# Ordering of the Pool engine's low-part subtraction in stage A against the Pool work around it

A Trainium2 kernel in raw Bass, reviewed for correctness before it was run.

## The reference

~~~python
import numpy as np
import jax
import jax.numpy as jnp
def _softmax(x, axis=-1):
    return jax.nn.softmax(x, axis=axis)
def _gelu(x):
    return jax.nn.gelu(x, approximate=True)
def _silu(x):
    return jax.nn.silu(x)
def _sigmoid(x):
    return jax.nn.sigmoid(x)
def _layernorm(x, axis=-1, eps=1e-05):
    m = jnp.mean(x, axis=axis, keepdims=True)
    v = jnp.var(x, axis=axis, keepdims=True)
    return (x - m) / jnp.sqrt(v + eps)
def _scatter_add(tgt, idx, src, axis=0):
    return tgt.at[idx].add(src)
def _segment_sum(src, seg, n):
    return jax.ops.segment_sum(src, seg, n)
kernel_name = 'mk_sandwich_d1_jaxref_r4_06d1b7'
def setup_inputs(seed: int=0):
    np.random.seed(seed)
    _w = jnp.asarray
    def _L0_attn_setup():
        import jax, jax.numpy as jnp
        import numpy as np
        D_MODEL = 256
        D_STATE = 16
        D_CONV = 4
        EXPAND = 2
        D_INNER = D_MODEL * EXPAND
        B = 1
        L = 512
        key = jax.random.key(seed)
        ks = jax.random.split(key, 8)
        s = lambda k, shape, scale: jax.random.normal(k, shape, dtype=jnp.float32) * scale
        return {'x': jax.random.normal(ks[0], (B, L, D_MODEL), dtype=jnp.float32), 'in_proj_w': s(ks[1], (D_INNER * 2, D_MODEL), D_MODEL ** (-0.5)), 'conv_w': s(ks[2], (D_INNER, 1, D_CONV), D_CONV ** (-0.5)), 'conv_b': jnp.zeros((D_INNER,), jnp.float32), 'x_proj_w': s(ks[3], (2 * D_STATE + 1, D_INNER), D_INNER ** (-0.5)), 'dt_proj_w': s(ks[4], (D_INNER, 1), 1.0), 'dt_proj_b': jnp.zeros((D_INNER,), jnp.float32), 'A_log': jnp.log(jnp.broadcast_to(jnp.arange(1, D_STATE + 1, dtype=jnp.float32), (D_INNER, D_STATE))), 'D': jnp.ones((D_INNER,), jnp.float32), 'out_proj_w': s(ks[5], (D_MODEL, D_INNER), D_INNER ** (-0.5))}
    _L0_attn_in = _L0_attn_setup()
    def _L0_ffn_setup():
        import jax, jax.numpy as jnp
        import numpy as np
        D, H, P, E, K, F = (256, 16, 64, 8, 2, 1024)
        B, S = (2, 512)
        NROT = 32
        BASE = 10000.0
        EPS = 1e-05
        def _ln(x, g, b):
            m = jnp.mean(x, -1, keepdims=True)
            v = jnp.mean(jnp.square(x - m), -1, keepdims=True)
            return (x - m) * jax.lax.rsqrt(v + EPS) * g + b
        def _rope(x):
            xr, xp = (x[..., :NROT], x[..., NROT:])
            half = NROT // 2
            inv = BASE ** (-jnp.arange(half, dtype=jnp.float32) / half)
            ang = jnp.arange(x.shape[2], dtype=jnp.float32)[:, None] * inv[None, :]
            cos, sin = (jnp.cos(ang), jnp.sin(ang))
            x1, x2 = (xr[..., :half], xr[..., half:])
            xr = jnp.concatenate([x1 * cos - x2 * sin, x1 * sin + x2 * cos], -1)
            return jnp.concatenate([xr, xp], -1)
        def _gate(x, Wsel):
            s = jax.nn.sigmoid(jnp.einsum('bsd,hed->bhse', x, Wsel))
            _, idx = jax.lax.top_k(s, K)
            mask = jax.nn.one_hot(idx, E, dtype=s.dtype).sum(-2)
            return s * mask
        def _moe_attn(x, Wq, Wk, Wv, Wo, Wsel_v, Wsel_o):
            q = _rope(jnp.einsum('bsd,hdp->bhsp', x, Wq))
            k = _rope(jnp.einsum('bsd,hdp->bhsp', x, Wk))
            gv = _gate(x, Wsel_v)
            v = jnp.einsum('bsd,bhse,hedp->bhsp', x, gv, Wv)
            att = jax.nn.softmax(jnp.einsum('bhsp,bhtp->bhst', q, k) / np.sqrt(P), axis=-1)
            o = jnp.einsum('bhst,bhtp->bhsp', att, v)
            go = _gate(x, Wsel_o)
            return jnp.einsum('bhsp,bhse,hepd->bsd', o, go, Wo)
        key = jax.random.key(seed)
        ks = jax.random.split(key, 10)
        f = lambda k, sh: jax.random.normal(k, sh, jnp.float32) * 0.02
        return dict(src=jax.random.normal(ks[0], (B, S, D), jnp.float32), Wq=f(ks[1], (H, D, P)), Wk=f(ks[2], (H, D, P)), Wv=f(ks[3], (H, E, D, P)), Wo=f(ks[4], (H, E, P, D)), Wsel_v=f(ks[5], (H, E, D)), Wsel_o=f(ks[6], (H, E, D)), ln1_g=jnp.ones(D, jnp.float32), ln1_b=jnp.zeros(D, jnp.float32), ln2_g=jnp.ones(D, jnp.float32), ln2_b=jnp.zeros(D, jnp.float32), W1=f(ks[7], (D, F)), b1=jnp.zeros(F, jnp.float32), W2=f(ks[8], (F, D)), b2=jnp.zeros(D, jnp.float32))
    _L0_ffn_in = _L0_ffn_setup()
    _d = {'L0_attn_x': _L0_attn_in['x'], 'L0_attn_in_proj_w': _L0_attn_in['in_proj_w'], 'L0_attn_conv_w': _L0_attn_in['conv_w'], 'L0_attn_conv_b': _L0_attn_in['conv_b'], 'L0_attn_x_proj_w': _L0_attn_in['x_proj_w'], 'L0_attn_dt_proj_w': _L0_attn_in['dt_proj_w'], 'L0_attn_dt_proj_b': _L0_attn_in['dt_proj_b'], 'L0_attn_A_log': _L0_attn_in['A_log'], 'L0_attn_D': _L0_attn_in['D'], 'L0_attn_out_proj_w': _L0_attn_in['out_proj_w'], 'L0_ffn_Wq': _L0_ffn_in['Wq'], 'L0_ffn_Wk': _L0_ffn_in['Wk'], 'L0_ffn_Wv': _L0_ffn_in['Wv'], 'L0_ffn_Wo': _L0_ffn_in['Wo'], 'L0_ffn_Wsel_v': _L0_ffn_in['Wsel_v'], 'L0_ffn_Wsel_o': _L0_ffn_in['Wsel_o'], 'L0_ffn_ln1_g': _L0_ffn_in['ln1_g'], 'L0_ffn_ln1_b': _L0_ffn_in['ln1_b'], 'L0_ffn_ln2_g': _L0_ffn_in['ln2_g'], 'L0_ffn_ln2_b': _L0_ffn_in['ln2_b'], 'L0_ffn_W1': _L0_ffn_in['W1'], 'L0_ffn_b1': _L0_ffn_in['b1'], 'L0_ffn_W2': _L0_ffn_in['W2'], 'L0_ffn_b2': _L0_ffn_in['b2']}
    _x0 = _d['L0_attn_x']
    _d['L0_attn_x'] = jax.random.normal(jax.random.fold_in(jax.random.key(seed), 1), (8, 512, 256), dtype=_x0.dtype)
    del _x0
    return _d
def reference(L0_attn_x, L0_attn_in_proj_w, L0_attn_conv_w, L0_attn_conv_b, L0_attn_x_proj_w, L0_attn_dt_proj_w, L0_attn_dt_proj_b, L0_attn_A_log, L0_attn_D, L0_attn_out_proj_w, L0_ffn_Wq, L0_ffn_Wk, L0_ffn_Wv, L0_ffn_Wo, L0_ffn_Wsel_v, L0_ffn_Wsel_o, L0_ffn_ln1_g, L0_ffn_ln1_b, L0_ffn_ln2_g, L0_ffn_ln2_b, L0_ffn_W1, L0_ffn_b1, L0_ffn_W2, L0_ffn_b2):
    def _L0_attn_ref(x, in_proj_w, conv_w, conv_b, x_proj_w, dt_proj_w, dt_proj_b, A_log, D, out_proj_w):
        import jax, jax.numpy as jnp
        import numpy as np
        D_MODEL = 256
        D_STATE = 16
        D_CONV = 4
        EXPAND = 2
        D_INNER = D_MODEL * EXPAND
        B = 1
        L = 512
        Bb = x.shape[0]
        xz = x @ in_proj_w.T
        x_ssm, z = jnp.split(xz, 2, axis=-1)
        xt = jnp.swapaxes(x_ssm, 1, 2)
        xc = jax.lax.conv_general_dilated(xt, conv_w, window_strides=(1,), padding=[(D_CONV - 1, 0)], feature_group_count=D_INNER, dimension_numbers=('NCH', 'OIH', 'NCH'))
        xc = xc + conv_b[None, :, None]
        xc = jax.nn.silu(jnp.swapaxes(xc, 1, 2))
        A = -jnp.exp(A_log)
        xp = xc @ x_proj_w.T
        dt_r = xp[..., :1]
        Bv = xp[..., 1:1 + D_STATE]
        Cv = xp[..., 1 + D_STATE:]
        dt = jax.nn.softplus(dt_r @ dt_proj_w.T + dt_proj_b)
        dA = jnp.exp(dt[..., None] * A)
        dBx = dt[..., None] * Bv[:, :, None, :] * xc[..., None]
        def step(h, inps):
            dA_t, dBx_t, C_t = inps
            h = dA_t * h + dBx_t
            y = jnp.einsum('bdn,bn->bd', h, C_t)
            return (h, y)
        h0 = jnp.zeros((Bb, D_INNER, D_STATE), x.dtype)
        _, ys = jax.lax.scan(step, h0, (jnp.swapaxes(dA, 0, 1), jnp.swapaxes(dBx, 0, 1), jnp.swapaxes(Cv, 0, 1)))
        y = jnp.swapaxes(ys, 0, 1) + xc * D
        return y * jax.nn.silu(z) @ out_proj_w.T
    def _L0_ffn_ref(src, Wq, Wk, Wv, Wo, Wsel_v, Wsel_o, ln1_g, ln1_b, ln2_g, ln2_b, W1, b1, W2, b2):
        import jax, jax.numpy as jnp
        import numpy as np
        D, H, P, E, K, F = (256, 16, 64, 8, 2, 1024)
        B, S = (2, 512)
        NROT = 32
        BASE = 10000.0
        EPS = 1e-05
        def _ln(x, g, b):
            m = jnp.mean(x, -1, keepdims=True)
            v = jnp.mean(jnp.square(x - m), -1, keepdims=True)
            return (x - m) * jax.lax.rsqrt(v + EPS) * g + b
        def _rope(x):
            xr, xp = (x[..., :NROT], x[..., NROT:])
            half = NROT // 2
            inv = BASE ** (-jnp.arange(half, dtype=jnp.float32) / half)
            ang = jnp.arange(x.shape[2], dtype=jnp.float32)[:, None] * inv[None, :]
            cos, sin = (jnp.cos(ang), jnp.sin(ang))
            x1, x2 = (xr[..., :half], xr[..., half:])
            xr = jnp.concatenate([x1 * cos - x2 * sin, x1 * sin + x2 * cos], -1)
            return jnp.concatenate([xr, xp], -1)
        def _gate(x, Wsel):
            s = jax.nn.sigmoid(jnp.einsum('bsd,hed->bhse', x, Wsel))
            _, idx = jax.lax.top_k(s, K)
            mask = jax.nn.one_hot(idx, E, dtype=s.dtype).sum(-2)
            return s * mask
        def _moe_attn(x, Wq, Wk, Wv, Wo, Wsel_v, Wsel_o):
            q = _rope(jnp.einsum('bsd,hdp->bhsp', x, Wq))
            k = _rope(jnp.einsum('bsd,hdp->bhsp', x, Wk))
            gv = _gate(x, Wsel_v)
            v = jnp.einsum('bsd,bhse,hedp->bhsp', x, gv, Wv)
            att = jax.nn.softmax(jnp.einsum('bhsp,bhtp->bhst', q, k) / np.sqrt(P), axis=-1)
            o = jnp.einsum('bhst,bhtp->bhsp', att, v)
            go = _gate(x, Wsel_o)
            return jnp.einsum('bhsp,bhse,hepd->bsd', o, go, Wo)
        src2 = _moe_attn(src, Wq, Wk, Wv, Wo, Wsel_v, Wsel_o)
        src = src + src2
        src = _ln(src, ln1_g, ln1_b)
        src2 = jax.nn.relu(src @ W1 + b1) @ W2 + b2
        src = src + src2
        return _ln(src, ln2_g, ln2_b)
    x = L0_attn_x
    x = x + _layernorm(_L0_attn_ref(_layernorm(x, axis=-1), L0_attn_in_proj_w, L0_attn_conv_w, L0_attn_conv_b, L0_attn_x_proj_w, L0_attn_dt_proj_w, L0_attn_dt_proj_b, L0_attn_A_log, L0_attn_D, L0_attn_out_proj_w), axis=-1)
    x = x + _layernorm(_L0_ffn_ref(_layernorm(x, axis=-1), L0_ffn_Wq, L0_ffn_Wk, L0_ffn_Wv, L0_ffn_Wo, L0_ffn_Wsel_v, L0_ffn_Wsel_o, L0_ffn_ln1_g, L0_ffn_ln1_b, L0_ffn_ln2_g, L0_ffn_ln2_b, L0_ffn_W1, L0_ffn_b1, L0_ffn_W2, L0_ffn_b2), axis=-1)
    return x
_drawn_inputs = setup_inputs
def setup_inputs(seed=0):
    import zlib
    import numpy as np
    out = dict(_drawn_inputs(seed))
    spreads = {'L0_attn_conv_b': (0.0, 0.1),
     'L0_attn_dt_proj_b': (0.0, 0.1),
     'L0_attn_D': (1.0, 0.2),
     'L0_ffn_ln1_g': (1.0, 0.2),
     'L0_ffn_ln1_b': (0.0, 0.1),
     'L0_ffn_ln2_g': (1.0, 0.2),
     'L0_ffn_ln2_b': (0.0, 0.1),
     'L0_ffn_b1': (0.0, 0.487),
     'L0_ffn_b2': (0.0, 0.1)}
    factors = {'L0_ffn_Wq': 8.0,
     'L0_ffn_Wk': 8.0,
     'L0_ffn_Wv': 8.0,
     'L0_ffn_Wo': 8.0,
     'L0_ffn_Wsel_v': 8.0,
     'L0_ffn_Wsel_o': 8.0}
    for name, (base, spread) in spreads.items():
        noise = np.random.default_rng([zlib.crc32(name.encode()), seed]).standard_normal(out[name].shape)
        drawn = base * np.exp(spread * noise) if base else spread * noise
        out[name] = jnp.asarray(drawn.astype(out[name].dtype))
    for name, factor in factors.items():
        out[name] = (out[name] * factor).astype(out[name].dtype)
    return out
~~~

## The kernel before

This version failed with a data race:

~~~text
RaceCondition: Serialization hazard (Pool instruction with Q7 core 4 reading SBUF partitions 64-79 then Pool instruction with Q7 core 0 reading SBUF partitions 64-79): the earlier instruction is Pool instruction #40 and engine Pool is only synchronized with Pool instructions through #36 when the current instruction issues; two Q7 cores both reading, or both writing, the same 16 SBUF partitions at the same time can corrupt data and hang the Pool engine (seen on trn2 hardware). Make the Pool engine wait for the earlier instruction's completion before it issues the current one.
Earlier instruction:
I-355 :  PL TensorTensor wait:S[scan_done]>=26 out=[dt.float32@state1_set:[[1024, 128], [1, 1024]]] in=[dt.float32@state1_set:[[1024, 128], [1, 1024]], dt.float32@c_rows_set+4608:[[8192, 128], [0, 2], [1, 512]]] op=AluOpType.mult  update:S[hc_done]++1
Current instruction:
I-357 :  PL TensorTensor wait:S[xp_done]>=4 out=[dt.float32r@xp_parts1_set+32768:[[512, 33], [1, 512]]] in=[dt.float32@xp_set+32768:[[512, 33], [1, 512]], dt.float32@xp_parts1_set+32768:[[512, 33], [1, 512]]] op=AluOpType.subtract  update:S[xp_low_done]++1
~~~

Parts that the change does not touch are left out, as marked.

~~~python
from contextlib import ExitStack
import numpy as np
import concourse.bass as bass
from concourse import mybir
F32, F32R = mybir.dt.float32, mybir.dt.float32r
ALU = mybir.AluOpType
ACT = mybir.ActivationFunctionType
AX = mybir.AxisListType
P = 128
NB, S, D = 8, 512, 256
TT = S // P
KD = D // P
DI = 512
CB = DI // P
NS = 16
TAPS = 4
XP = 2 * NS + 1
H, E, HP, F = 16, 8, 64, 1024
PAIRS = H // 2
EP = E // 2
FB = F // P
NROT, BASE = 32, 10000.0
EPS = 1e-5
G = 2 * H * E
GP = G // PAIRS
BLOCKS = 2 * EP
LOW_ROW = P // 2
XPP = LOW_ROW + XP
Q_SCALE = HP ** -0.5
CREDIT = 1
class Norm:
    def __init__(self, ctx, nc, name, eps):
        sem = lambda what: ctx.enter_context(nc.semaphore(f"{name}_{what}"))
        buf = lambda what, n: ctx.enter_context(nc.sbuf_tensor(f"{name}_{what}b", [P, n], F32))
# ... lines 35 to 41 left out
    COMBINE = 6
# ... lines 43 to 46 left out
    def statistics(self, dve, i, rows):
# ... lines 48 to 56 left out
        dve.scalar_tensor_tensor(self.apart[:, :], self.apart[:, :], D / 4.0, self.apart[:, :],
                                 ALU.mult, ALU.mult).then_inc(done, 1)
        dve.tensor_scalar(self.avg[:, :], self.avg[:, :], 0.5, None, ALU.mult).then_inc(done, 1)
        dve.wait_ge(done, at + 4)
        dve.tensor_tensor(self.var[:, :], self.spread[:, :], self.apart[:, :], ALU.add).then_inc(done, 1)
# ... lines 62 to 84 left out
def stage_a(nc, d, const):
    with ExitStack() as ctx:
        def sb(name, shape, dtype=F32):
            return ctx.enter_context(nc.sbuf_tensor(name, shape, dtype))
        def sem(name):
            return ctx.enter_context(nc.semaphore(name))
        ps = ctx.enter_context(nc.psum_tensor("ps_a", [P, 8, S], F32))
        ident = const["ident"]
        HALF = CB // 2
        SLOTS = 2 * NS
        RING, GROUP = 4, 4
        Y_BANK, DBX_BANK, B_BANK = 0, 2, 4
        EVEN, ODD = (6, 7), (7, 6)
        FIRST_BANK = dict(xnT=(6, 7), x=(0, 1, 2, 3), conv=(4, 5, 6, 7), xp=(0,), dt=(1, 2, 3, 0))
        w_in = sb("w_in", [P, KD, 2 * DI])
        w_xp = sb("w_xp", [P, CB, XPP])
        w_dt = sb("w_dt", [XPP + 1, DI])
        w_out = sb("w_out", [P, CB, D])
        w_sel = sb("w_sel", [P, KD, G])
        conv_w = sb("conv_w", [P, CB, TAPS])
        conv_b = sb("conv_b", [P, CB])
        conv_diag = sb("conv_diag", [P, CB * TAPS, P])
        pick = sb("pick", [XPP, XP], F32R)
        d_skip = sb("d_skip", [P, CB])
        a_log = sb("a_log", [P, CB * NS])
        a_exp = sb("a_exp", [P, CB * NS])
        a_neg = sb("a_neg", [P, CB, NS])
        ones = sb("ones", [P, 1])
        eps = sb("eps_a", [P, 1])
        x_in = sb("x_in", [P, TT, D])
        xnT = sb("xnT", [P, KD, S])
        work = sb("work", [P, CB, S])
        xp = sb("xp", [XPP + 1, S])
        xp_parts = [sb(f"xp_parts{n}", [XPP, S], F32R) for n in range(2)]
        xc, dt, du = ([sb(f"{name}{n}", [P, CB, S]) for n in range(2)] for name in ("xc", "dt", "du"))
        zs = sb("zs", [P, CB, S])
        yz = sb("yz", [P, CB, S])
        c_rows = sb("c_rows", [P, NS, S])
        dA, h = ([sb(f"{name}{n}", [P, HALF, S]) for n in range(RING)] for name in ("dA", "state"))
        x1, mo = (sb(name, [P, TT, D]) for name in ("x1_a", "mo"))
        x2 = sb("x2", [P, TT, D])
        xn = x2
        x2T = sb("x2T", [P, KD, S])
        sg = sb("sg", [P, PAIRS, TT, GP])
        ln_x, ln_m, ln_a = (Norm(ctx, nc, n, eps[:, 0:1]) for n in ("ln_x", "ln_m", "ln_a"))
        early_tiles = dict(ident=ident, w_in=w_in, conv_w=conv_w, conv_b=conv_b)
        const_tiles = dict(w_xp=w_xp, w_dt=w_dt, a_log=a_log, d_skip=d_skip, w_out=w_out, w_sel=w_sel)
        early_loaded, consts_loaded = sem("early_loaded"), sem("consts_loaded")
        all_early, all_consts = 16 * len(early_tiles), 16 * len(const_tiles)
        x_loaded, x_res_loaded = sem("x_loaded"), sem("x_res_loaded")
        fills, all_fills = sem("fills"), 3 + RING
        a_step, diag_done, pick_done = sem("a_step"), sem("diag_done"), sem("pick_done")
        xnT_psum, xnT_done, z_psum, zs_done = sem("xnT_psum"), sem("xnT_done"), sem("z_psum"), sem("zs_done")
        xs_psum, xs_done, conv_psum, xc_done = sem("xs_psum"), sem("xs_done"), sem("conv_psum"), sem("xc_done")
        xp_psum, xp_done, xp_low_done, dt_psum = sem("xp_psum"), sem("xp_done"), sem("xp_low_done"), sem("dt_psum")
        soft_done, relu_done, dt_done, du_done = sem("soft_done"), sem("relu_done"), sem("dt_done"), sem("du_done")
        held = sem("held_a")
        c_stored, c_loaded = sem("c_stored"), [sem(f"c_loaded{q}") for q in range(NS // GROUP)]
        b_psum = sem("b_psum")
        dA_done, dBx_done, scan_done, hc_done = sem("dA_done"), sem("dBx_done"), sem("scan_done"), sem("hc_done")
        y_psum, skip_done, yz_done = sem("y_psum"), sem("skip_done"), sem("yz_done")
        mo_psum, mo_done, x1_done = sem("mo_psum"), sem("mo_done"), sem("x1_done")
        x2T_psum, x2T_done = sem("x2T_psum"), sem("x2T_done")
        sel_psum, sg_done = sem("sel_psum"), sem("sg_done")
        x1_stored, x2T_stored, sg_stored = sem("x1_stored"), sem("x2T_stored"), sem("sg_stored")
        SOFT = CB + 4
        CH = CB // HALF
        def head_bank(step, m, first):
            if first:
                return FIRST_BANK[step][m]
            return (ODD if step == "dt" else EVEN)[m % 2]
        def half(v, f):
            return v[:, f * HALF:(f + 1) * HALF, :]
        def step_sizes(eng, b, par, f):
            eng.wait_ge(relu_done, b * CB + HALF * (f + 1))
            eng.wait_ge(soft_done, b * SOFT + 4 * (f + 1))
            eng.tensor_tensor(half(dt[par], f), half(dt[par], f), half(work, f), ALU.add).then_inc(dt_done, 1)
        def inputs_x(eng, b, par, f):
            eng.wait_ge(dt_done, b * CH + f + 1)
            eng.tensor_tensor(half(du[par], f), half(dt[par], f), half(xc[par], f), ALU.mult).then_inc(du_done, 1)
        def turns(eng, turn):
            turn(0, 0, False, True)
            with eng.Fori(0, NB // 2 - 1) as pair:
                turn(pair * 2 + 1, 1, True, True)
                turn(pair * 2 + 2, 0, True, True)
            turn(NB - 1, 1, True, False)
        block = ctx.enter_context(nc.Block())
        @block.sync
        def _(sp):
            for s in (x1_done, x1_stored, x2T_stored, sg_stored, sg_done):
                sp.sem_inc(s, CREDIT)
            def tiles(name, i):
                return d[name][bass.ds(i, 1)].rearrange("b (t p) c -> p b t c", p=P)
            def load_x(i):
                sp.dma_start(x_in[:, :, :].unsqueeze(1), tiles("x", i)).then_inc(x_loaded, 16)
            def store_c(b):
                sp.wait_ge(xp_done, b * 2 + 2)
                sp.dma_start(d["c_rows"][bass.ds(b, 1)].rearrange("b n s -> n b s"), xp[1 + NS:1 + 2 * NS, :].unsqueeze(1)).then_inc(c_stored, 16)
                sp.wait_ge(c_stored, b * 16 + 16)
                sp.sem_inc(held, 1)
            def load_c(b, q, weighed=None):
                at = slice(q * GROUP, (q + 1) * GROUP)
                rows = d["c_rows"][bass.ds(b, 1), at].rearrange("b n s -> b (n s)").partition_broadcast(P)
                if weighed is not None:
                    sp.wait_ge(hc_done, weighed)
                sp.dma_start(c_rows[:, at, :].rearrange("p n s -> p (n s)").unsqueeze(1), rows).then_inc(c_loaded[q], 16)
            def residual(c):
                sp.wait_ge(x1_stored, CREDIT + c * 16)
                sp.dma_start(x1[:, :, :].unsqueeze(1), tiles("x", c)).then_inc(x_res_loaded, 16)
                sp.wait_ge(x1_done, CREDIT + c + 1)
                sp.dma_start(tiles("x1", c), x1[:, :, :].unsqueeze(1)).then_inc(x1_stored, 16)
            def store_x2T(c):
                sp.wait_ge(x2T_done, c * KD + KD)
                sp.dma_start(d["xT"][bass.ds(c, 1)].rearrange("b p k s -> p b k s"), x2T[:, :, :].unsqueeze(1)).then_inc(x2T_stored, 16)
            def store_scores(c):
                sp.wait_ge(sg_done, CREDIT + c * 2 + 2)
                sp.dma_start(d["scores"][:, :, bass.ds(c, 1)].rearrange("j p b t c -> p b j (t c)"),
                             sg[:, :, :, :].rearrange("p j t c -> p j (t c)").unsqueeze(1)).then_inc(sg_stored, 16)
            def turn(i, par, has_tail, has_head):
                b, c = i + 1, i - 1
                if has_head:
                    sp.wait_ge(ln_x.out_done, i * TT + TT)
                    load_x(b)
                if has_tail:
                    load_c(i, 3, i * SLOTS)
                    residual(c)
                if has_head:
                    store_c(b)
                    for q in range(3):
                        load_c(b, q, i * SLOTS + NS + GROUP * (q + 1))
                if has_tail:
                    store_x2T(c)
                    store_scores(c)
            load_x(0)
            for n, t in early_tiles.items():
                sp.dma_start(t[:], d[n]).then_inc(early_loaded, 16)
            for n, t in const_tiles.items():
                sp.dma_start(t[:], d[n]).then_inc(consts_loaded, 16)
            store_c(0)
            for q in range(NS // GROUP):
                load_c(0, q)
            turns(sp, turn)
            residual(NB - 1)
            store_x2T(NB - 1)
            store_scores(NB - 1)
            sp.wait_ge(x1_stored, CREDIT + 16 * NB)
            sp.wait_ge(x2T_stored, CREDIT + 16 * NB)
            sp.wait_ge(sg_stored, CREDIT + 16 * NB)
        @block.gpsimd
        def _(pool):
            pool.memset(eps[:, :], EPS).then_inc(fills, 1)
            pool.memset(ones[:, :], 1.0).then_inc(fills, 1)
            pool.memset(xp[:, :], 1.0).then_inc(fills, 1)
            for n in range(RING):
                pool.memset(dA[n][:, :, :], 0.0).then_inc(fills, 1)
            def low_xp(b, par):
                pool.wait_ge(xp_done, b * 2 + 2)
                low = xp_parts[par][LOW_ROW:XPP, :]
                pool.tensor_tensor(low, xp[LOW_ROW:XPP, :], low.bitcast(F32), ALU.subtract).then_inc(xp_low_done, 1)
            def gate_y(c, f):
                pool.wait_ge(skip_done, (c * CH + f + 1) * HALF)
                pool.wait_ge(zs_done, c * CB + CB)
                pool.tensor_tensor(half(yz, f), half(yz, f), half(zs, f), ALU.mult).then_inc(yz_done, 1)
            def weigh(i, s):
                n, state = s % NS, h[s % RING][:, :, :]
                pool.wait_ge(scan_done, i * SLOTS + s + 1)
                if s < NS and n % GROUP == 0:
                    pool.wait_ge(c_loaded[n // GROUP], i * 16 + 16)
                pool.tensor_tensor(state, state, c_rows[:, n, :].unsqueeze(1).to_broadcast([P, HALF, S]), ALU.mult).then_inc(hc_done, 1)
            def turn(i, par, has_tail, has_head):
                b, c = i + 1, i - 1
                for s in range(SLOTS):
                    weigh(i, s)
                    if s == 2 and has_tail:
                        gate_y(c, 1)
                    elif s == 18:
                        gate_y(i, 0)
                    if has_head:
                        if s == 25:
                            low_xp(b, 1 - par)
                        elif s == 27:
                            step_sizes(pool, b, 1 - par, 0)
                        elif s == 28:
                            inputs_x(pool, b, 1 - par, 0)
                        elif s == 30:
                            step_sizes(pool, b, 1 - par, 1)
                        elif s == 31:
                            inputs_x(pool, b, 1 - par, 1)
            low_xp(0, 0)
            turns(pool, turn)
            gate_y(NB - 1, 1)
        @block.tensor
        def _(pe):
            def turn_input(b, first=False):
                pe.wait_ge(ln_x.out_done, b * TT + TT)
                if not first:
                    pe.wait_ge(zs_done, b * CB)
                for k in range(KD):
                    for t in range(TT):
                        mm = pe.transpose(ps[:, head_bank("xnT", k, first), t * P:(t + 1) * P], xn[:, t, k * P:(k + 1) * P], ident[:, :])
                    mm.then_inc(xnT_psum, 1)
            def project_block(bank, block_of, done):
                for k in range(KD):
                    mm = pe.matmul(ps[:, bank, :], w_in[:, k, block_of * P:(block_of + 1) * P], xnT[:, k, :],
                                   start=(k == 0), stop=(k == KD - 1))
                mm.then_inc(done, 1)
            def project_x(b, m, has_tail, first=False):
                if m == 0:
                    pe.wait_ge(xnT_done, b * KD + KD)
                    if has_tail:
                        pe.wait_ge(mo_done, (b - 2) * 2 + 2)
                elif m >= 2 and not first:
                    pe.wait_ge(xs_done, b * CB + m - 1)
                project_block(head_bank("x", m, first), m, xs_psum)
            def project_z(i, m, has_tail):
                if m == 0:
                    pe.wait_ge(relu_done, i * CB + CB)
                    if has_tail:
                        pe.wait_ge(sg_done, CREDIT + (i - 1) * 2)
                elif m >= 2:
                    pe.wait_ge(zs_done, i * CB + m - 1)
                project_block(EVEN[m % 2], CB + m, z_psum)
            def convolve(b, m, taps=range(TAPS), first=False):
                if 0 in taps:
                    if first:
                        pe.wait_ge(xs_done, b * CB + m + 1)
                    elif m >= 2:
                        pe.wait_ge(xc_done, b * CB + m - 1)
                    elif m == 0:
                        pe.wait_ge(xs_done, b * CB + CB)
                for far in taps:
                    mm = pe.matmul(ps[:, head_bank("conv", m, first), far:S], conv_diag[:, m * TAPS + TAPS - 1 - far, :],
                                   work[:, m, 0:S - far], start=(far == 0), stop=(far == TAPS - 1))
                if TAPS - 1 in taps:
                    mm.then_inc(conv_psum, 1)
            def project_xp(b, par, blocks=range(CB), first=False):
                if 0 in blocks:
                    pe.wait_ge(xc_done, b * CB + CB)
                for k in blocks:
                    mm = pe.matmul(ps[0:XPP, head_bank("xp", 0, first), :], w_xp[:, k, :], xc[par][:, k, :],
                                   start=(k == 0), stop=(k == CB - 1))
                if CB - 1 in blocks:
                    mm.then_inc(xp_psum, 1)
            def project_dt(b, m, first=False):
                if m == 0:
                    pe.wait_ge(xp_done, b * 2 + 2)
                elif m >= 2 and not first:
                    pe.wait_ge(relu_done, b * CB + m - 1)
                pe.matmul(ps[:, head_bank("dt", m, first), :], w_dt[:, m * P:(m + 1) * P], xp[:, :],
                          start=True, stop=True).then_inc(dt_psum, 1)
            def spread_b(b, s, par, first=False):
                row = 1 + s % NS
                if s == 0:
                    pe.wait_ge(xp_low_done, b + 1)
                if not first:
                    pe.wait_ge(dBx_done, b * SLOTS + s - 1)
                pe.matmul(ps[:, B_BANK + s % 2, :], pick[:, row:row + 1].to_broadcast([XPP, P]), xp_parts[par][:, :],
                          start=True, stop=True).then_inc(b_psum, 1)
            def sum_y(i, s, after_half):
                n, f = s % NS, s // NS
                pe.wait_ge(hc_done, i * SLOTS + s + 1)
                if n == 0 and after_half:
                    pe.wait_ge(skip_done, (i * CH + f) * HALF)
                for m in range(HALF):
                    mm = pe.matmul(ps[:, Y_BANK + m, :], ident[:, :], h[s % RING][:, m, :], start=(n == 0), stop=(n == NS - 1))
                mm.then_inc(y_psum, 1)
            def project_out(c, t, b=None):
                bank, at = EVEN[t // 2], slice(t * P, (t + 1) * P)
                if t == 0:
                    pe.wait_ge(yz_done, c * CH + CH)
                    pe.wait_ge(zs_done, (c + 2) * CB if b is not None else NB * CB)
                    if b is not None:
                        pe.wait_ge(xnT_done, b * KD + KD)
                for k in range(CB):
                    mm = pe.matmul(ps[:, bank, (t % 2) * D:(t % 2 + 1) * D], yz[:, k, at], w_out[:, k, :],
                                   start=(k == 0), stop=(k == CB - 1))
                if t % 2:
                    mm.then_inc(mo_psum, 1)
            def turn_x2(c, b=None):
                pe.wait_ge(ln_a.out_done, c * TT + TT)
                pe.wait_ge(mo_done, c * 2 + 2)
                if b is not None:
                    pe.wait_ge(relu_done, b * CB + CB)
                for k in range(KD):
                    for t in range(TT):
                        mm = pe.transpose(ps[:, ODD[k], t * P:(t + 1) * P], x2[:, t, k * P:(k + 1) * P], ident[:, :])
                    mm.then_inc(x2T_psum, 1)
            def select(c, part):
                if part == 0:
                    pe.wait_ge(x2T_done, c * KD + KD)
                for t in range(2):
                    at = slice((2 * part + t) * P, (2 * part + t + 1) * P)
                    for k in range(KD):
                        mm = pe.matmul(ps[:, ODD[part], t * G:(t + 1) * G], x2T[:, k, at], w_sel[:, k, :], start=(k == 0), stop=(k == KD - 1))
                mm.then_inc(sel_psum, 1)
            def turn(i, par, has_tail, has_head):
                b, c = i + 1, i - 1
                for s in range(SLOTS):
                    if s + 2 < SLOTS:
                        spread_b(i, s + 2, par)
                    elif has_head:
                        spread_b(b, s + 2 - SLOTS, 1 - par)
                    if s < CB:
                        project_z(i, s, has_tail)
                    if has_head:
                        if s == 5:
                            turn_input(b)
                        elif 10 <= s < 14:
                            project_x(b, s - 10, has_tail)
                        elif 14 <= s < 22:
                            convolve(b, (s - 14) // 2, range(0, 2) if s % 2 == 0 else range(2, 4))
                        elif s in (23, 24):
                            project_xp(b, 1 - par, range(2 * (s - 23), 2 * (s - 22)))
                        elif s in (26, 27):
                            project_dt(b, 2 * s - 52)
                            project_dt(b, 2 * s - 51)
                    if has_tail:
                        if 6 <= s < 10:
                            project_out(c, s - 6, b if has_head else None)
                        elif s == 28:
                            turn_x2(c, b if has_head else None)
                        elif s in (29, 30):
                            select(c, s - 29)
                    if s >= 2:
                        sum_y(i, s - 2, has_tail or s - 2 >= NS)
                    elif has_tail:
                        sum_y(c, SLOTS - 2 + s, True)
            pe.wait_ge(early_loaded, all_early)
            turn_input(0, first=True)
            for m in range(CB):
                project_x(0, m, False, first=True)
            pe.wait_ge(diag_done, 1)
            for m in range(CB):
                convolve(0, m, first=True)
            pe.wait_ge(consts_loaded, all_consts)
            pe.wait_ge(fills, all_fills)
            project_xp(0, 0, first=True)
            for m in range(CB):
                project_dt(0, m, first=True)
            pe.wait_ge(pick_done, 1)
            spread_b(0, 0, 0, first=True)
            spread_b(0, 1, 0, first=True)
            turns(pe, turn)
            sum_y(NB - 1, SLOTS - 2, True)
            sum_y(NB - 1, SLOTS - 1, True)
            for t in range(TT):
                project_out(NB - 1, t)
# ... lines 432 to 435 left out
        def _(act):
            def exps():
                act.preload_act_table_set("natural_log_exp_and_others")
            def keep_input(b, first=False):
                if not first:
                    act.wait_ge(z_psum, b * CB)
                for k in range(KD):
                    act.wait_ge(xnT_psum, b * KD + k + 1)
                    act.activation(xnT[:, k, :], ps[:, head_bank("xnT", k, first), :], ACT.Copy).then_inc(xnT_done, 1)
            def keep_x(b, m, first=False):
                if m == 0 and not first:
                    act.wait_ge(dt_done, b * CH)
                act.wait_ge(xs_psum, b * CB + m + 1)
# ... lines 449 to 461 left out
            def keep_xp(b, par, first=False):
                act.wait_ge(xp_psum, b + 1)
                if not first:
                    act.wait_ge(c_stored, b * 16)
                    act.wait_ge(xp_low_done, b)
                bank = ps[0:XPP, head_bank("xp", 0, first), :]
                act.activation(xp_parts[par][:, :], bank, ACT.Copy).then_inc(xp_done, 1)
# ... lines 469 to 483 left out
            def decay(b, s, par, first=False):
                n, f = s % NS, s // NS
                if n == 0:
                    act.wait_ge(dt_done, b * CH + f + 1)
                if not first:
                    act.wait_ge(scan_done, b * SLOTS + s - RING + 1)
                for m in range(HALF):
                    act.activation(dA[s % RING][:, m, 1:S], dt[par][:, HALF * f + m, 1:S], ACT.Exp,
# ... lines 492 to 508 left out
            def turn(i, par, has_tail, has_head):
                b, c = i + 1, i - 1
                lead = RING - 1
                for s in range(SLOTS):
                    if s + lead < SLOTS:
                        decay(i, s + lead, par, first=not has_tail and s + lead < RING)
                    elif has_head:
                        decay(b, s + lead - SLOTS, 1 - par)
                    if s in (2, 4):
                        silu_z(i, s - 2, has_tail)
# ... lines 519 to 535 left out
                    if has_tail:
# ... lines 537 to 544 left out
                        elif s == 31:
                            sigmoid(c, 0)
                            sigmoid(c, 1)
                            exps()
            act.wait_ge(fills, all_fills)
            exps()
            ln_x.first_guess(act, 0)
# ... lines 552 to 577 left out
        def _(dve):
            rows_in, rows_n = (lambda t: x_in[:, t, :]), (lambda t: xn[:, t, :])
            rows_m, rows_1, rows_2 = (lambda t: mo[:, t, :]), (lambda t: x1[:, t, :]), (lambda t: x2[:, t, :])
            def stats_x(b):
                dve.wait_ge(x_loaded, b * 16 + 16)
                ln_x.statistics(dve, b, rows_in)
            def norm_x(b, c=None):
                if c is not None:
                    dve.wait_ge(sg_done, CREDIT + c * 2)
                ln_x.newton(dve, b)
                ln_x.normalise(dve, rows_in, rows_n)
            def inputs(b, s, par, first=False):
                f = s // NS
                if s % NS == 0:
                    dve.wait_ge(du_done, b * CH + f + 1)
                if not first:
                    dve.wait_ge(scan_done, b * SLOTS + s)
                dve.wait_ge(b_psum, b * SLOTS + s + 1)
                dve.tensor_tensor(ps[:, DBX_BANK:DBX_BANK + HALF, :], half(du[par], f),
                                  ps[:, B_BANK + s % 2, :].unsqueeze(1).to_broadcast([P, HALF, S]), ALU.mult).then_inc(dBx_done, 1)
            def scan(i, s, first):
                dve.wait_ge(dA_done, (i * SLOTS + s + 1) * HALF)
                dve.wait_ge(dBx_done, i * SLOTS + s + 1)
                if not (first and s < RING):
                    dve.wait_ge(y_psum, i * SLOTS + s - RING + 1)
                dve.tensor_tensor_scan(h[s % RING][:, :, :].rearrange("p c s -> p (c s)"),
                                       dA[s % RING][:, :, :].rearrange("p c s -> p (c s)"),
                                       ps[:, DBX_BANK:DBX_BANK + HALF, :].rearrange("p c s -> p (c s)"),
                                       0.0, ALU.mult, ALU.add).then_inc(scan_done, 1)
            def skip(c, f, par, first=False):
                dve.wait_ge(y_psum, c * SLOTS + (f + 1) * NS)
                if not first:
                    dve.wait_ge(mo_psum, (c - 1) * 2 + 2)
                for m in range(HALF):
# ... lines 612 to 620 left out
            def stats_a(c):
# ... lines 622 to 625 left out
                ln_a.statistics(dve, c, rows_1)
            def norm_a(c, b=None):
                if b is not None:
                    dve.wait_ge(xnT_psum, b * KD + KD)
                ln_a.newton(dve, c)
                ln_a.normalise(dve, rows_1, rows_2)
            def turn(i, par, has_tail, has_head):
                b, c = i + 1, i - 1
                for s in range(SLOTS):
                    scan(i, s, not has_tail)
                    if s + 1 < SLOTS:
                        inputs(i, s + 1, par)
                    elif has_head:
                        inputs(b, 0, 1 - par)
                    if has_head:
                        if s == 1:
                            stats_x(b)
                        elif s == 3:
                            norm_x(b, c if has_tail else None)
                    if has_tail:
                        if s == 2:
# ... lines 647 to 652 left out
                        elif s == 15:
                            norm_a(c, b if has_head else None)
                    if s == 18:
                        skip(i, 0, par, first=not has_tail)
            dve.wait_ge(fills, all_fills)
            stats_x(0)
            norm_x(0)
# ... lines 660 to 676 left out
def stage_b(nc, d, const, acc):
    with ExitStack() as ctx:
        def sb(name, shape, dtype=F32):
            return ctx.enter_context(nc.sbuf_tensor(name, shape, dtype))
        def parts(name, shape):
            return [sb(f"{name}_{part}", shape, F32R) for part in ("high", "low")]
        def sem(name):
            return ctx.enter_context(nc.semaphore(name))
        ps = ctx.enter_context(nc.psum_tensor("ps_b", [P, 8, S], F32))
# ... lines 686 to 689 left out
        GROUPS = TT * GP // E
# ... lines 691 to 719 left out
        RING = 4
# ... lines 721 to 739 left out
        N = BLOCKS
        VSUM = 2 * 2 * 3
        GATE = 3
        TOPS, RANK = 4, 13
        RAW, OUT = 0, 6
        PAIR_BANK = (4, 6, 4, 6)
        SPREAD_BANK = (6, 2, 4, 2)
        ATTEND_BANK = (4, 5)
        GT_BANK = 6
        HALVES = list(range(NROT // 2, NROT)) + list(range(NROT // 2))
# ... lines 750 to 753 left out
        def _(sp):
# ... lines 755 to 785 left out
            pair(PAIRS - 1, False)
        def turns(eng, start, batch, pair_start=None):
            def pair(j, more):
                if pair_start:
# ... lines 790 to 798 left out
        def _(pool):
# ... lines 800 to 823 left out
            def above(it, step, k, src):
# ... lines 825 to 828 left out
                pool.sem_inc(held, 1)
                pool.tensor_scalar(hit[:, :, :], far[:, :, :], 0.0, None, ALU.is_ge).then_inc(rank_step, 1)
                pool.wait_ge(rank_step, step + 2)
                pool.tensor_tensor(rank[:, :, :], hit[:, :, :], first_g, ALU.mult).then_inc(rank_step, 1)
# ... lines 833 to 839 left out
            def rank_two(it, b):
                step = CREDIT + it * RANK + 3
                first_above(it, step, 1)
                pool.tensor_scalar(picked[:, :, :], far[:, :, :], 0.0, None, ALU.is_ge).then_inc(rank_step, 1)
                pool.wait_ge(rank_step, step + 2)
                pool.sem_inc(held, 1)
                pool.tensor_scalar(hit[:, :, :], picked[:, :, :], -2.0, None, ALU.mult).then_inc(rank_step, 1)
                pool.wait_ge(rank_step, step + 3)
                pool.sem_inc(held, 1)
# ... lines 849 to 851 left out
            def rank_four(it, b):
                step = CREDIT + it * RANK + 10
                first_above(it, step, 3)
                pool.tensor_scalar(hit[:, :, :], far[:, :, :], 0.0, None, ALU.is_ge).then_inc(rank_step, 1)
                pool.wait_ge(rank_step, step + 2)
                pool.tensor_tensor(picked[:, :, :], picked[:, :, :], hit[:, :, :], ALU.add).then_inc(rank_step, 1)
# ... lines 858 to 901 left out
        def _(pe):
# ... lines 903 to 947 left out
            def attend(it, h, c):
# ... lines 949 to 955 left out
                mm = pe.matmul(ps[:, bank, :], vv[:, h, c, :], probT[0][:, n % RING, :], start=(c == 0), stop=last)
                if not last:
                    mm = pe.matmul(ps[0:HP, bank, :], vv[:, h, c, 0:HP], probT[1][:, n % RING, :], start=False, stop=False)
                mm.then_inc(pv_psum, 1)
# ... lines 960 to 1023 left out
        def _(act):
# ... lines 1025 to 1028 left out
            def high_wqk(j, used):
                act.wait_ge(w_loaded["wqk"], j * 16 + 16)
                if used is not None:
                    act.wait_ge(raw_psum, used)
                act.activation(wqk[0][:], w_in["wqk"][:], ACT.Copy).then_inc(w_high["wqk"], 1)
# ... lines 1034 to 1070 left out
            def start():
                act.preload_act_table_set("natural_log_exp_and_others")
                high_wqk(0, None)
                high_half(0, "wv", 0)
                high_half(0, "wv", 1)
# ... lines 1076 to 1246 left out
def stage_c(nc, d, const, acc):
    with ExitStack() as ctx:
        def sb(name, shape, dtype=F32):
            return ctx.enter_context(nc.sbuf_tensor(name, shape, dtype))
        def parts(name, shape):
            return [sb(f"{name}_{part}", shape, F32R) for part in ("high", "low")]
        def sem(name):
            return ctx.enter_context(nc.semaphore(name))
        ps = ctx.enter_context(nc.psum_tensor("ps_c", [P, 8, S], F32))
# ... lines 1256 to 1334 left out
        def _(pe):
# ... lines 1336 to 1339 left out
            def turn_acc(b, first=False):
                pe.wait_ge(accT_done, b + 1)
                if not first:
                    pe.wait_ge(ln1.out_done, b * TT)
                for t in range(TT):
# ... lines 1345 to 1347 left out
            def turn_a(b, first=False):
                pe.wait_ge(a_done, b + 1)
                if not first:
                    pe.wait_ge(aT_low, b)
                for k in range(KD):
# ... lines 1353 to 1440 left out
        def _(dve):
# ... lines 1442 to 1447 left out
            def norm1(b, first=False):
# ... lines 1449 to 1452 left out
                dve.wait_ge(aff1_done, b + 1)
                if not first:
                    dve.wait_ge(aT_psum, b)
                    dve.wait_ge(ab_done, b)
# ... lines 1457 to 1506 left out
def layout(inputs):
# ... lines 1508 to 1526 left out
    out["first"] = np.tile(np.arange(E, 0, -1, dtype=np.float32), (P, 1))
# ... lines 1528 to 1538 left out
    inv = np.float32(BASE) ** (-np.arange(half, dtype=np.float32) / np.float32(half))
    ang = np.arange(S, dtype=np.float32)[:, None] * inv[None, :]
    cos, sin = np.cos(ang).T.astype(np.float32), np.sin(ang).T.astype(np.float32)
    flat = np.ones((HP - NROT, S), np.float32)
    for name, parts in (("cos", (cos, cos, flat)), ("sin", (-sin, sin, 0 * flat))):
        table = np.tile(np.concatenate(parts), (2, 1))
        if name == "sin":
            table = table[np.concatenate([np.arange(half, NROT), np.arange(half), np.arange(NROT, HP)])[None, :] + HP * np.arange(2)[:, None]].reshape(P, S)
        out[name] = np.stack([table * np.float32(Q_SCALE), table], axis=1)
    row = np.arange(E)[:, None] + np.arange(P)[None, :] // HP * E
    takes = (np.arange(2 * E)[:, None, None] == row[None]).astype(np.float32).reshape(2 * E, BLOCKS * P)
    spread = np.zeros((P, BLOCKS * P), np.float32)
    spread[:2 * E] = spread[LOW_ROW:LOW_ROW + 2 * E] = takes
# ... lines 1552 to 1556 left out
def program(nc, d):
    d["xT"] = nc.dram_tensor("xT_scratch", (NB, P, KD, S), F32, kind="Internal").ap()
    d["x1"] = nc.dram_tensor("x1_scratch", (NB, S, D), F32, kind="Internal").ap()
    d["c_rows"] = nc.dram_tensor("c_scratch", (NB, NS, S), F32, kind="Internal").ap()
    d["scores"] = nc.dram_tensor("scores_scratch", (PAIRS, P, NB, TT, GP), F32, kind="Internal").ap()
    with nc.sbuf_tensor("ident", [P, P], F32) as ident:
        const = {"ident": ident}
        stage_a(nc, d, const)
        with nc.sbuf_tensor("acc", [P, NB, KD, S], F32) as acc:
            stage_b(nc, d, const, acc)
            stage_c(nc, d, const, acc)
def kernel(**inputs):
# ... lines 1569 to 1572 left out
    d = {n[3:]: nc.dram_tensor(n, v.shape, mybir.dt.from_np(v.dtype), kind="ExternalInput").ap() for n, v in arrays.items()}
    d["out"] = nc.dram_tensor("out_0", (NB, S, D), F32, kind="ExternalOutput").ap()
# ... lines 1575 to 1578 left out
~~~

## The change

The kernel splits the projected rows `xp` into a float32r high part and a low remainder, and Pool computes the remainder on partitions 64 to 96. That instruction starts at partition 64 while the neighbouring Pool work covers all 128 partitions, so different Q7 cores touch the same partitions. The change makes `low_xp` wait for the preceding `weigh` through `hc_done`, and makes Pool wait on `xp_low_done` before it issues anything further. The first call is preceded by a wait on `fills`, which covers the initial memsets.

~~~diff
--- before.py
+++ after.py
@@ -236,12 +236,15 @@
             pool.memset(ones[:, :], 1.0).then_inc(fills, 1)
             pool.memset(xp[:, :], 1.0).then_inc(fills, 1)
             for n in range(RING):
                 pool.memset(dA[n][:, :, :], 0.0).then_inc(fills, 1)
-            def low_xp(b, par):
+            def low_xp(b, par, weighed=None):
+                if weighed is not None:
+                    pool.wait_ge(hc_done, weighed)
                 pool.wait_ge(xp_done, b * 2 + 2)
                 low = xp_parts[par][LOW_ROW:XPP, :]
                 pool.tensor_tensor(low, xp[LOW_ROW:XPP, :], low.bitcast(F32), ALU.subtract).then_inc(xp_low_done, 1)
+                pool.wait_ge(xp_low_done, b + 1)
             def gate_y(c, f):
                 pool.wait_ge(skip_done, (c * CH + f + 1) * HALF)
                 pool.wait_ge(zs_done, c * CB + CB)
                 pool.tensor_tensor(half(yz, f), half(yz, f), half(zs, f), ALU.mult).then_inc(yz_done, 1)
@@ -260,17 +263,18 @@
                     elif s == 18:
                         gate_y(i, 0)
                     if has_head:
                         if s == 25:
-                            low_xp(b, 1 - par)
+                            low_xp(b, 1 - par, i * SLOTS + s + 1)
                         elif s == 27:
                             step_sizes(pool, b, 1 - par, 0)
                         elif s == 28:
                             inputs_x(pool, b, 1 - par, 0)
                         elif s == 30:
                             step_sizes(pool, b, 1 - par, 1)
                         elif s == 31:
                             inputs_x(pool, b, 1 - par, 1)
+            pool.wait_ge(fills, all_fills)
             low_xp(0, 0)
             turns(pool, turn)
             gate_y(NB - 1, 1)
         @block.tensor
~~~

## The check

The check is the build for the chip, then a run in the instruction-level simulator with its race detector on. The run must end, and the outputs must be finite and agree with the reference within bounds. The ways it can end:

A. it passes
B. a data race: two accesses to the same memory (SBUF, PSUM or DRAM) that nothing orders, a PSUM bank conflict among them
C. a semaphore race: a wait that different increments can meet, or an increment or clear that is not ordered with a wait and can change what the wait sees
D. deadlock or hang: instructions wait on each other for ever, whether the build finds the cycle, the simulator stops, or the run times out
E. NaN or inf turns up in an output or on the way
F. wrong values: finite, but they differ from the reference by more than the check allows
G. a read of memory that was never written or still holds another tile's data, or an access out of bounds
H. the build refuses the kernel: no space, an operand or instruction that the hardware rules do not allow, or a check of the builder such as low-precision accumulation
I. the chip stops the program with an error

## The review, before the run

**The reported hazard, front side.** The earlier instruction is `weigh(0, 25)` on all partitions; the current one is `low_xp` on 33 partitions from 64. By the message, core 4 serves partitions 64-79 in the first and core 0 serves them in the second. The Trainium skill (GPSIMD Engine Reference) says consecutive Pool instructions are no barrier between Q7 cores, so program order does not help.

The old reach, "through #36", fits the code. By the message, `weigh(0, 25)` is #40. `scan_done>=26` implies scan 25, which waited `y_psum` >= 22, hence `hc_done` >= 22, which is `weigh(0, 21)`, #36.

The new wait is `i * SLOTS + s + 1` at s = 25, or 32i + 26. Only `weigh` increments `hc_done`, once per slot and 32 per turn, so exactly `weigh(i, 25)` meets it. Nothing stands between that weigh and `low_xp`: the `gate_y` calls sit at s = 2 and s = 18. A weigh completes only when all eight cores have finished it, and each core works in order, so both `gate_y` calls are covered too.

**Back side.** `weigh(i, 26)` would run core 4 on partitions that cores 0 to 2 may still be using. Its own waits do not depend on this `low_xp`. The new `pool.wait_ge(xp_low_done, b + 1)` closes this. `low_xp` runs once per b from 0 to 7, so its b-th call raises the count to b + 1. `step_sizes` at 27 and later instructions follow that wait.

**First call.** Seven memsets increment `fills`, and `all_fills` is 3 + 4 = 7. The memsets were already ordered through `project_xp`, which waits `fills` before `xp_done` can rise. `weigh(0, 0)` was ordered through `spread_b`, `inputs` and `scan`; it now has a direct wait as well.

**Loop trips.** Turns are 0, then 1 to 6 in the `Fori`, then 7. Turn 7 has no head and makes no call. Parity and b agree with `keep_xp` and `spread_b`. The new expressions are linear in the loop register, as existing waits are.

**Deadlock.** Each new wait is on an earlier Pool instruction. `low_xp` already waited for `xp_done`, fed by `project_xp` at PE slots 23 and 24. Those need no Pool slot after 25. The first PE consumer of the low part is `spread_b(b, 0)` at slot 30. No cycle appears.

**Semaphore races.** `hc_done`, `xp_low_done` and `fills` are incremented by Pool alone, only rise, and are never cleared in the code shown. Each new threshold has one set of increments that meets it.

**Buffers.** `keep_xp(b)` waits `xp_low_done` >= b and `c_stored` >= 16b before overwriting `xp`. `xp_parts` is double buffered. PE issues `spread_b` for turn b - 2 before the `project_xp(b)` that releases `keep_xp(b)`. The B banks alternate, with `dBx_done` >= 32b + s - 1 covering the read two slots earlier.

**Data and operands.** The subtraction is unchanged. Both inputs and the output start at partition 64, it stays off PSUM, and the copy writes all 97 rows first. The in-place low part addresses the same elements for reading and writing.

**Other Pool work.** In stage A every other compute instruction starts at partition 0, including the 98-partition memset of `xp`, so core and partition agree. In stage B the visible ranking operations use `[:, :, :]`.

**Least trust.** The earlier run stopped in turn 0 at slot 25, so that report vouches for nothing after it. Parts of stage B's Pool body and most of stage C are not shown. A Pool instruction starting at partition 64 there would raise the same hazard. The visible code gives no example: the full-height `far`, `hit`, `picked` and `rank` tiles avoid it. This remains the main doubt.

Chances: A 0.68, B 0.15, C 0.03, D 0.03, E 0.01, F 0.05, G 0.02, H 0.02, I 0.01.

Forecast: A.

## The result

The version failed with a data race.

~~~text
PsumBankConflict: PSUM bank conflict (core 0): PE WRITE(ps_a) and the earlier Activation READ(ps_a) both use PSUM bank 6, partitions 0-31, and nothing orders them: the earlier instruction is Activation instruction #824 and engine PE is only synchronized with Activation instructions through #822. Two engines may not access one 2048-byte PSUM bank within the same 32-partition quadrant at the same time, reads included and whether or not their bytes overlap (here partitions 0-127 on Activation and 0-127 on PE): the bank is one single-ported RAM per partition and the hardware does not arbitrate. On trn2 the NEFF runs to completion and NRT reports TRAINIUM_NC_ERROR_TYPE_PSUM_COLLISION (NRT_EXEC_COMPLETED_WITH_ERR, code 1004), a colliding read can return corrupted data and a colliding Activation or DVE write is mostly dropped; measured for every pairing of a PE write, an Activation read or write and a DVE read or write in one block, clean across quadrants and across banks. Order the two with a semaphore wait, or put them on different banks. (neuron-cc's scheduler fences such pairs, in a pass concourse does not run; Tile serializes the accesses to each PSUM bank.)
Prior Instruction I-3102 : ACT Activation wait:S[sel_psum]>=14 out=[dt.float32@sg_set+64:[[1024, 128], [32, 2], [128, 8], [1, 32]]] in=[dt.float32@ps_a_set+3072:[[4096, 128], [1, 512]], 0, 1, 0] func=ActivationFunctionType.Sigmoid  update:S[sg_done]++1
Current Instruction I-2097 :  PE Matmult wait:S[zs_done]>=32 out=[dt.float32@ps_a_set+3072:[[4096, 128], [1, 256]]] in=[dt.float32@w_out_set:[[1024, 128], [1, 256]], dt.float32@yz_set:[[2048, 128], [1, 128]]] start_tensor_calc=True stop_tensor_calc=False tile_size=(128, 128) tile_position=(0, 0) 
~~~

## The repair

A later version passed the same check. Against the failing version:

~~~diff
--- before.py
+++ after.py
@@ -425,18 +425,19 @@
             project_xp(0, 0, first=True)
             for m in range(CB):
                 project_dt(0, m, first=True)
             pe.wait_ge(pick_done, 1)
             spread_b(0, 0, 0, first=True)
             spread_b(0, 1, 0, first=True)
             turns(pe, turn)
             sum_y(NB - 1, SLOTS - 2, True)
             sum_y(NB - 1, SLOTS - 1, True)
+            pe.wait_ge(sg_done, CREDIT + (NB - 1) * 2)
             for t in range(TT):
                 project_out(NB - 1, t)
             turn_x2(NB - 1)
             select(NB - 1, 0)
             select(NB - 1, 1)
         @block.scalar
         def _(act):
             def exps():
                 act.preload_act_table_set("natural_log_exp_and_others")
~~~

## Why

**The two instructions.** The PE matmul reads the starts of `w_out` and `yz`, writes `ps_a` at offset 3072, which is 6 × 512 and so bank 6, and waits `zs_done` >= 32. That is the first matmul of `project_out(c, 0)` with `b` None, where the wait is `NB * CB` = 32.

Two calls have that form: `project_out(6, 0)` at slot 6 of turn 7, and `project_out(7, 0)` after `turns(pe, turn)`. The Activation instruction waits `sel_psum` >= 14. `select` raises `sel_psum` twice per `c`, so 14 is `select(6, 1)`, which PE issues at slot 30 of turn 7. The write follows that read, so it is the epilogue call, `project_out(NB - 1, t)` with t = 0.

The earlier read is therefore `sigmoid(6, 1)`, called under `elif s == 31:` in ACT's turn 7. Its output offset `sg_set+64` is t = 2, the second half of the scores.

**Why the bank is shared.** `EVEN, ODD = (6, 7), (7, 6)`. `select(c, 1)` writes `ODD[1]`, bank 6, and `project_out` with t = 0 or 1 writes `EVEN[0]`, also bank 6.

**What orders them inside the turns.** `project_z(i, 0, has_tail)` waits `pe.wait_ge(sg_done, CREDIT + (i - 1) * 2)` at slot 0. The last sigmoid of `c` = i - 2 brings `sg_done` to `CREDIT` + 2(i - 1), so PE cannot reach that turn's `project_out` at slots 6 to 9 before the previous sigmoids are finished. In turn 7 this wait is 13, which covers `c` = 5.

**What is missing after the turns.** The sigmoids of `c` = 6 would have been covered by `project_z` of a turn 8, which does not exist. The epilogue's `project_out(7, 0)` waits only `yz_done` >= 16 and `zs_done` >= 32.

- `zs_done` >= 32 is already awaited by `project_out(6, 0)` at slot 6 of PE's turn 7, before `select(6, 1)` is issued, so it says nothing of `sigmoid(6, 1)`. By its name it comes from `silu_z`, whose body is left out and which ACT calls at slots 2 and 4.
- `yz_done` >= 16 leads back through `gate_y(7, 1)`, `skip(7, 1)`, `sum_y(7, 31)`, `weigh(7, 31)` and `scan(7, 31)` to `decay(7, 31)`. ACT issues that decay at slot 28, because it leads by `RING - 1` = 3.

Neither reaches slot 31. The tool agrees: PE is synchronised with Activation through #822, and the read is #824. Which instruction #822 is cannot be settled, since ACT's code just before the sigmoids is left out.

**The repair.** The one added line, `pe.wait_ge(sg_done, CREDIT + (NB - 1) * 2)`, waits for 15: one credit plus two sigmoids for each `c` from 0 to 6. The fifteenth count is `sigmoid(6, 1)` itself, so PE cannot write bank 6 before that read is complete. Bank 7 is covered too: `sigmoid(6, 0)` is earlier in ACT's order, and `project_out(7, 2)` is the first epilogue matmul there.

The line restores the order that `project_z` gives in the turns. It cures the fault rather than silencing the check. It has nothing unrelated beside it.

**The change under review.** The edits to `low_xp` have no part in this. The epilogue code was already there before them, and the earlier run stopped in turn 0, at `scan_done` >= 26. This run went through turn 7 without the Pool hazard, and the version that passed kept those edits. The first tool message itself asks for the wait that `hc_done` now gives; no run shows the other two added Pool waits apart.

## On a chip

It can do harm on a chip if the two accesses overlap in time: the skill page on PSUM says the hardware does not arbitrate a shared bank and quadrant, the run ends with `PSUM_COLLISION` (status 1004), and a colliding read mostly returns wrong data. A `project_out` that overtook the sigmoid would also overwrite scores not yet read, as the code shows. Whether the timing on a chip brings them together is not run.

## The review in hindsight

The review was right that the new Pool waits close the Q7 hazard without a cycle; the run reached turn 7 and bears that out. It also wrote "The earlier run stopped in turn 0 at slot 25, so that report vouches for nothing after it", which was the right warning.

The step that went wrong came next: for the unvouched region it named only further Pool instructions, in "A Pool instruction starting at partition 64 there would raise the same hazard." It named no other source for its 0.15 chance of a data race. Of PSUM, the buffer paragraph checked only the B banks. Banks 6 and 7 were never traced, the last turn is named only for `low_xp`, and PE's epilogue is not mentioned.

The printed code was enough, although the body of `sigmoid` is left out. `EVEN, ODD = (6, 7), (7, 6)` puts `select(c, 1)` and `project_out(c, 0)` on bank 6. The only printed PE wait on `sg_done` is in `project_z`, which runs inside `turn`. Asking which wait covers `sigmoid(6, 1)` before the epilogue's `project_out(7, 0)` finds none among the printed waits.

## What to carry to other kernels

When a fix clears a race that stopped an early run, treat everything after that point as unchecked, on every engine and in every memory. In a software-pipelined loop, list the waits that a stage borrows from another stage's instruction in the next trip, and check that the epilogue, where that instruction no longer runs, repeats them. For each PSUM bank the epilogue touches, find the last access, read or write, by each other engine and the semaphore count that proves it finished; in this kernel a full count from an earlier stage of that engine, `zs_done` >= 32, proved nothing about its later read.
